# Pairwise wave schedule for the eight units, with the layer-norm variance moved to ScalarE accumulation and two input loads moved to the sync queue

A Trainium2 kernel in raw Bass, reviewed for correctness before it was run.

## The reference

~~~python
import numpy as np
import jax
import jax.numpy as jnp
def _softmax(x, axis=-1):
    return jax.nn.softmax(x, axis=axis)
def _gelu(x):
    return jax.nn.gelu(x, approximate=True)
def _silu(x):
    return jax.nn.silu(x)
def _sigmoid(x):
    return jax.nn.sigmoid(x)
def _layernorm(x, axis=-1, eps=1e-05):
    m = jnp.mean(x, axis=axis, keepdims=True)
    v = jnp.var(x, axis=axis, keepdims=True)
    return (x - m) / jnp.sqrt(v + eps)
def _scatter_add(tgt, idx, src, axis=0):
    return tgt.at[idx].add(src)
def _segment_sum(src, seg, n):
    return jax.ops.segment_sum(src, seg, n)
kernel_name = 'mk_vit_tower_postln_d1_tok_img256_r4_32b039'
def setup_inputs(seed: int=0):
    np.random.seed(seed)
    _w = jnp.asarray
    def _rec_inputs():
        import jax
        import jax.numpy as jnp
        _rk = jax.random.key(seed)
        x = -7.10856e-05 + 0.999911 * jax.random.normal(jax.random.fold_in(_rk, 1), (2, 64, 128, 64), jnp.float32)
        return x
    x = _rec_inputs()
    def _L0_tok_setup():
        import jax, jax.numpy as jnp
        import numpy as np
        PATCH_LEN = 16
        STRIDE = 8
        PAD = 8
        key = jax.random.key(seed)
        k1, k2 = jax.random.split(key)
        x = jax.random.normal(k1, (32, 64, 128, 64), dtype=jnp.float32)
        in_feat = 64 * (PATCH_LEN // 2 + 1) * 2
        W = jax.random.normal(k2, (64, in_feat), dtype=jnp.float32) * 0.02
        return {'x': x, 'W': W}
    _L0_tok_all = _L0_tok_setup()
    _L0_tok_in = {k: v for k, v in _L0_tok_all.items() if k in ('W',)}
    del _L0_tok_all
    def _L0_attn_setup():
        import jax, jax.numpy as jnp
        import numpy as np
        GAMMA = 0.96875
        ROPE_THETA = 10000.0
        def _rope(x):
            B, S, d = x.shape
            inv_freq = 1.0 / ROPE_THETA ** (jnp.arange(0, d, 2, dtype=jnp.float32) / d)
            angles = jnp.arange(S, dtype=jnp.float32)[:, None] * inv_freq[None, :]
            cos = jnp.cos(angles).astype(x.dtype)
            sin = jnp.sin(angles).astype(x.dtype)
            xs = x.reshape(B, S, d // 2, 2)
            x0, x1 = (xs[..., 0], xs[..., 1])
            out = jnp.stack([x0 * cos - x1 * sin, x1 * cos + x0 * sin], axis=-1)
            return out.reshape(B, S, d)
        def _decay_mask(S, dtype):
            n = jnp.arange(S)[:, None]
            m = jnp.arange(S)[None, :]
            diff = n - m
            D = jnp.exp(jnp.maximum(diff, 0).astype(jnp.float32) * np.log(GAMMA))
            return jnp.where(diff >= 0, D, 0.0).astype(dtype)
        key = jax.random.key(seed)
        k1, k2, k3, k4 = jax.random.split(key, 4)
        H = 64
        X = jax.random.normal(k1, (4, 2048, H), dtype=jnp.float32)
        W_Q = jax.random.normal(k2, (H, H), dtype=jnp.float32) / H
        W_K = jax.random.normal(k3, (H, H), dtype=jnp.float32) / H
        W_V = jax.random.normal(k4, (H, H), dtype=jnp.float32) / H
        return {'X': X, 'W_Q': W_Q, 'W_K': W_K, 'W_V': W_V}
    _L0_attn_all = _L0_attn_setup()
    _L0_attn_in = {k: v for k, v in _L0_attn_all.items() if k in ('W_Q', 'W_K', 'W_V')}
    del _L0_attn_all
    def _L0_ffn_setup():
        import jax, jax.numpy as jnp
        import numpy as np
        B, T, IN_DIM = (64, 64, 64)
        HID, OUT_DIM = (128, 64)
        N_LAYERS, N_EXPERTS, N_SHARED = (2, 16, 1)
        key = jax.random.key(seed)
        ks = jax.random.split(key, 10)
        s = 0.02
        x = jax.random.normal(ks[0], (B, T, IN_DIM), dtype=jnp.float32)
        route_id = jax.random.randint(ks[1], (B,), 0, N_EXPERTS)
        Wi = jax.random.normal(ks[2], (HID, IN_DIM), dtype=jnp.float32) * s
        bi = jnp.zeros((HID,), dtype=jnp.float32)
        Wr = jax.random.normal(ks[3], (N_LAYERS, N_EXPERTS, HID, HID), dtype=jnp.float32) * s
        br = jax.random.normal(ks[4], (N_LAYERS, N_EXPERTS, HID), dtype=jnp.float32) * s
        Ws = jax.random.normal(ks[5], (N_LAYERS, N_SHARED, HID, HID), dtype=jnp.float32) * s
        bs = jax.random.normal(ks[6], (N_LAYERS, N_SHARED, HID), dtype=jnp.float32) * s
        Wo = jax.random.normal(ks[7], (OUT_DIM, HID), dtype=jnp.float32) * s
        bo = jnp.zeros((OUT_DIM,), dtype=jnp.float32)
        return {'x': x, 'route_id': route_id, 'Wi': Wi, 'bi': bi, 'Wr': Wr, 'br': br, 'Ws': Ws, 'bs': bs, 'Wo': Wo, 'bo': bo}
    _L0_ffn_all = _L0_ffn_setup()
    _L0_ffn_in = {k: v for k, v in _L0_ffn_all.items() if k in ('route_id', 'Wi', 'bi', 'Wr', 'br', 'Ws', 'bs', 'Wo', 'bo')}
    del _L0_ffn_all
    return {'x': x, 'L0_tok_W': _L0_tok_in['W'], 'L0_attn_W_Q': _L0_attn_in['W_Q'], 'L0_attn_W_K': _L0_attn_in['W_K'], 'L0_attn_W_V': _L0_attn_in['W_V'], 'L0_ffn_route_id': _L0_ffn_in['route_id'], 'L0_ffn_Wi': _L0_ffn_in['Wi'], 'L0_ffn_bi': _L0_ffn_in['bi'], 'L0_ffn_Wr': _L0_ffn_in['Wr'], 'L0_ffn_br': _L0_ffn_in['br'], 'L0_ffn_Ws': _L0_ffn_in['Ws'], 'L0_ffn_bs': _L0_ffn_in['bs'], 'L0_ffn_Wo': _L0_ffn_in['Wo'], 'L0_ffn_bo': _L0_ffn_in['bo']}
def reference(x, L0_tok_W, L0_attn_W_Q, L0_attn_W_K, L0_attn_W_V, L0_ffn_route_id, L0_ffn_Wi, L0_ffn_bi, L0_ffn_Wr, L0_ffn_br, L0_ffn_Ws, L0_ffn_bs, L0_ffn_Wo, L0_ffn_bo):
    import jax
    import jax.numpy as jnp
    def _L0_tok_ref(x, W):
        import jax, jax.numpy as jnp
        import numpy as np
        PATCH_LEN = 16
        STRIDE = 8
        PAD = 8
        B, C, T, V = x.shape
        xp = jnp.pad(x, ((0, 0), (0, 0), (0, PAD), (0, 0)), mode='edge')
        Tp = T + PAD
        N = (Tp - PATCH_LEN) // STRIDE + 1
        idx = jnp.arange(N)[:, None] * STRIDE + jnp.arange(PATCH_LEN)[None, :]
        patches = xp[:, :, idx, :]
        patches = jnp.transpose(patches, (0, 4, 2, 3, 1))
        xf = jnp.fft.rfft(patches, axis=-2, norm='ortho')
        F = xf.shape[-2]
        x_real = xf.real.reshape(B, V, N, F * C)
        x_imag = xf.imag.reshape(B, V, N, F * C)
        x_emb = jnp.concatenate([x_real, x_imag], axis=-1)
        x_emb = x_emb @ W.T
        return x_emb.reshape(B, V * N, -1)
    def _L0_attn_ref(X, W_Q, W_K, W_V):
        import jax, jax.numpy as jnp
        import numpy as np
        GAMMA = 0.96875
        ROPE_THETA = 10000.0
        def _rope(x):
            B, S, d = x.shape
            inv_freq = 1.0 / ROPE_THETA ** (jnp.arange(0, d, 2, dtype=jnp.float32) / d)
            angles = jnp.arange(S, dtype=jnp.float32)[:, None] * inv_freq[None, :]
            cos = jnp.cos(angles).astype(x.dtype)
            sin = jnp.sin(angles).astype(x.dtype)
            xs = x.reshape(B, S, d // 2, 2)
            x0, x1 = (xs[..., 0], xs[..., 1])
            out = jnp.stack([x0 * cos - x1 * sin, x1 * cos + x0 * sin], axis=-1)
            return out.reshape(B, S, d)
        def _decay_mask(S, dtype):
            n = jnp.arange(S)[:, None]
            m = jnp.arange(S)[None, :]
            diff = n - m
            D = jnp.exp(jnp.maximum(diff, 0).astype(jnp.float32) * np.log(GAMMA))
            return jnp.where(diff >= 0, D, 0.0).astype(dtype)
        B, S, _ = X.shape
        D = _decay_mask(S, X.dtype)
        Q = _rope(X @ W_Q)
        K = _rope(X @ W_K)
        V = X @ W_V
        ret = jnp.einsum('bqd,bkd->bqk', Q, K) * D[None]
        return ret @ V
    def _L0_ffn_ref(x, route_id, Wi, bi, Wr, br, Ws, bs, Wo, bo):
        import jax, jax.numpy as jnp
        import numpy as np
        B, T, IN_DIM = (64, 64, 64)
        HID, OUT_DIM = (128, 64)
        N_LAYERS, N_EXPERTS, N_SHARED = (2, 16, 1)
        flat = x.reshape(-1, x.shape[-1])
        n_tok = flat.shape[0]
        route = jnp.repeat(route_id, n_tok // route_id.shape[0])
        h = jax.nn.relu(flat @ Wi.T + bi)
        n_layers, n_experts = (Wr.shape[0], Wr.shape[1])
        for l in range(n_layers):
            shared = (jnp.einsum('nd,shd->snh', h, Ws[l]) + bs[l][:, None, :]).mean(axis=0)
            routed = jnp.zeros_like(h)
            for e in range(n_experts):
                ye = h @ Wr[l, e].T + br[l, e]
                routed = routed + jnp.where((route == e)[:, None], ye, 0.0)
            h = jax.nn.relu(shared + routed + h)
        out = h @ Wo.T + bo
        return out.reshape(*x.shape[:-1], out.shape[-1])
    h = _L0_tok_ref(x, L0_tok_W)
    h = _layernorm(h + _L0_attn_ref(h, L0_attn_W_Q, L0_attn_W_K, L0_attn_W_V), axis=-1)
    h = _layernorm(h + _L0_ffn_ref(h, L0_ffn_route_id, L0_ffn_Wi, L0_ffn_bi, L0_ffn_Wr, L0_ffn_br, L0_ffn_Ws, L0_ffn_bs, L0_ffn_Wo, L0_ffn_bo), axis=-1)
    return h
_drawn_inputs = setup_inputs
def setup_inputs(seed=0):
    import zlib
    import numpy as np
    out = dict(_drawn_inputs(seed))
    spreads = {'L0_ffn_bi': (0.0, 0.499), 'L0_ffn_bo': (0.0, 0.1)}
    factors = {'L0_attn_W_Q': 3.063,
     'L0_attn_W_K': 3.012,
     'L0_attn_W_V': 3.0,
     'L0_ffn_Wi': 2.684,
     'L0_ffn_Wr': 7.03,
     'L0_ffn_br': 8.0,
     'L0_ffn_Ws': 7.127,
     'L0_ffn_bs': 8.0}
    for name, (base, spread) in spreads.items():
        noise = np.random.default_rng([zlib.crc32(name.encode()), seed]).standard_normal(out[name].shape)
        drawn = base * np.exp(spread * noise) if base else spread * noise
        out[name] = jnp.asarray(drawn.astype(out[name].dtype))
    for name, factor in factors.items():
        out[name] = (out[name] * factor).astype(out[name].dtype)
    return out
~~~

## The kernel before

This version passed the check below.

~~~python
from contextlib import ExitStack
import numpy as np
import concourse.bass as bass
from concourse import mybir
ALU = mybir.AluOpType
ACT = mybir.ActivationFunctionType
AX_X = mybir.AxisListType.X
F32 = mybir.dt.float32
I32 = mybir.dt.int32
B, C, T, V = 2, 64, 128, 64
PATCH, STRIDE = 16, 8
NPATCH = T // STRIDE
SEQ = V * NPATCH
RF = 2 * (PATCH // 2 + 1)
D = 64
OS = 4
OG = D // OS
TQ = STRIDE // 2
HB = NPATCH // 2
NT = 2 * B
CH = 128
NCH = SEQ // CH
UC = 2
UB = NCH // UC
NU = B * UB
UT = UC * CH
HID = 128
NL, NE = 2, 16
NG = 64
GT = B * SEQ // NG
CG = CH // GT
UG = UC * CG
GAMMA = 0.96875
THETA = 10000.0
EPS = 1e-5
STATE_DECAY = GAMMA ** CH
PROJ, QKT, SCORE, RET, H1T, IN, L0, L0T, L1, L1T, OUT = range(11)
RING = (IN, L0, L0T, L1, L1T)
LAYER = (L0, L1)
LAYER_T = (L0T, L1T)
NORMS = (RET, OUT)
PACKED = [("wqk", 2 * D), ("wvc", D), ("center", D), ("mask", CH), ("ident", CH), ("wsh", NL * HID),
          ("wvT", 2 * D), ("w_in", HID), ("w_out", HID), ("b_out", CH), ("b_in", 1), ("b_sh", NL),
          ("b_routed", NL * HID), ("expert_ids", 1)]
def packed_at(name):
    at = 0
    for n, w in PACKED:
        if n == name:
            return at, at + w
        at += w
def wave():
    return [(k, s - k) for s in range(NU + OUT) for k in range(OUT, -1, -1) if 0 <= s - k < NU]
def turn(stages, k, u):
    runs = [x for x in wave() if x[0] in stages]
    return runs.index((k, u)) + 1
def constants():
    f = np.arange(PATCH // 2 + 1)[:, None] * np.arange(PATCH)[None, :] * (2 * np.pi / PATCH)
    dft = np.concatenate([np.cos(f), -np.sin(f)]) / np.sqrt(PATCH)
    dft_blocks = np.zeros((OS, RF, OS, PATCH))
    for s in range(OS):
        dft_blocks[s, :, s, :] = dft
    inv_freq = (1.0 / THETA ** (np.arange(0, D, 2, dtype=np.float32) / np.float32(D))).astype(np.float32)
    angle = (np.arange(SEQ, dtype=np.float32)[:, None] * inv_freq[None, :]).astype(np.float64)
    local = np.arange(SEQ) % CH
    decay = np.stack([GAMMA ** (local + 1.0), GAMMA ** (CH - 1.0 - local)], 1)
    cos = decay[:, :, None, None] * np.cos(angle)[:, None, :, None] * np.ones(2)
    sin = decay[:, :, None, None] * np.sin(angle)[:, None, :, None] * np.array([-1.0, 1.0])
    rope = np.stack([cos, sin]).reshape(2, NCH, CH, 2 * D).transpose(2, 0, 1, 3)
    key, query = np.arange(CH)[:, None], np.arange(CH)[None, :]
    center = np.eye(D) - 1.0 / D
    f32 = lambda a: np.ascontiguousarray(a, np.float32)
    return {
        "dft": f32(dft_blocks.reshape(OS * RF, OS * PATCH)),
        "rope": f32(rope),
        "mask": f32(np.where(query >= key, GAMMA ** -float(CH), 0.0)),
        "ident": f32(np.eye(CH)),
        "center": f32(np.concatenate([center, center])),
        "expert_ids": f32(np.arange(NE)[:, None]),
    }
def build(nc, x, w_tok, small, route, w_routedT, rope, out):
    with ExitStack() as ctx:
        def sb(name, shape, dt=F32):
            return ctx.enter_context(nc.sbuf_tensor(name, shape, dt))
        def sem(name):
            return ctx.enter_context(nc.semaphore(name))
        bank = [ctx.enter_context(nc.psum_tensor(f"bank{i}", [128, 512], F32)) for i in range(8)]
        x_sb = sb("x_sb", [128, B, NPATCH, TQ, V])
        wtok_sb = sb("wtok_sb", [OS * RF, OS * PATCH + OG * C])
        small_sb = sb("small_sb", [128, packed_at("expert_ids")[1]])
        rope_sb = sb("rope_sb", [128, 2, NCH, 2 * D])
        route_sb = sb("route_sb", [NE, NG], I32)
        wroute = sb("wroute", [HID, NG, NL, HID])
        def packed(name, rows=128):
            a, b = packed_at(name)
            return small_sb[0:rows, a:b]
        mask, ident = packed("mask"), packed("ident")
        w_qk = packed("wqk")
        w_vh = small_sb[:, packed_at("wvc")[0]:packed_at("center")[1]]
        weff = sb("weff", [128, TQ + 1, 2, D])
        y_sb = sb("y_sb", [128, B, V, NPATCH])
        qk = sb("qk", [128, NU, UC, 2 * D])
        rope_tmp = sb("rope_tmp", [128, 2, UC, 2 * D])
        vh = sb("vh", [128, NU, UC, 2 * D])
        qT = sb("qT", [D, 3, UT])
        kT = sb("kT", [D, 2, UT])
        sT = sb("sT", [128, 2, UC, CH])
        state = sb("state", [D, B * NCH, D])
        hsum = sb("hsum", [128, 2, UC, D])
        sq = sb("sq", [128, 2, UC, D])
        stat = sb("stat", [128, 2 * NU, 3, UC])
        h1 = sb("h1", [128, NU, UC, D])
        h1b = sb("h1b", [128, NU, UC, D])
        h1T = sb("h1T", [D, 2, UT])
        z = sb("z", [128, NL, 2, UC, HID])
        hid = sb("hid", [HID, NL + 1, 2, UT])
        res = sb("res", [128, NU, UC, D])
        onehot = sb("onehot", [NE, NG])
        route_f = sb("route_f", [NE, NG])
        bias = sb("bias", [HID, NL, NG])
        wres = sb("wres", [HID, NL, HID])
        wo_c = sb("wo_c", [HID, D])
        bo_c = sb("bo_c", [128, D])
        wtok_in, x_in = sem("wtok_in"), [sem(f"x_in{i}") for i in range(NT)]
        small_in, rope_in, route_in = sem("small_in"), sem("rope_in"), sem("route_in")
        gathered = [sem(f"gathered{u}") for u in range(NU)]
        stored = sem("stored")
        weff_mm, setup_mm, tok_mm, pad_mm = sem("weff_mm"), sem("setup_mm"), sem("tok_mm"), sem("pad_mm")
        qk_mm, vh_mm, qkT_mm, score_mm = sem("qk_mm"), sem("vh_mm"), sem("qkT_mm"), sem("score_mm")
        norm_mm, h1T_mm, in_mm, layer_mm, layerT_mm = (sem("norm_mm"), sem("h1T_mm"), sem("in_mm"), sem("layer_mm"),
                                                       sem("layerT_mm"))
        weff_done, weff_act, pad_zero, pad_sum = sem("weff_done"), sem("weff_act"), sem("pad_zero"), sem("pad_sum")
        route_cast, onehot_done, wres_done = sem("route_cast"), sem("onehot_done"), sem("wres_done")
        wvc_done, setup_done = sem("wvc_done"), sem("setup_done")
        y_first, y_second, y_pad = sem("y_first"), sem("y_second"), sem("y_pad")
        rope_parts, rope_done, vh_done = sem("rope_parts"), sem("rope_done"), sem("vh_done")
        qT_done, kT_done, masked, state_done = sem("qT_done"), sem("kT_done"), sem("masked"), sem("state_done")
        sum_done, sq_done, ms_done, var_done = sem("sum_done"), sem("sq_done"), sem("ms_done"), sem("var_done")
        sd_done, rstd_done, norm_done, h1b_done = sem("sd_done"), sem("rstd_done"), sem("norm_done"), sem("h1b_done")
        h1T_done, in_done, z_done, biased, relu_done = (sem("h1T_done"), sem("in_done"), sem("z_done"), sem("biased"),
                                                        sem("relu_done"))
        tok_bank = [bank[0], bank[1], bank[6], bank[7]]
        pad_ps = bank[5][:, 0:B * V].rearrange("p (b v) -> p b v", b=B)
        qk_ps = bank[2][:, 0:UC * 2 * D].rearrange("p (c d) -> p c d", c=UC)
        vh_ps = bank[3][:, 0:UC * 2 * D].rearrange("p (c d) -> p c d", c=UC)
        qkT_ps = bank[4][:, 0:UT]
        h1T_ps = bank[4][0:D, UT:2 * UT]
        sT_ps = bank[5][:, 0:UT].rearrange("p (c n) -> p c n", c=UC)
        state_ps = bank[5][0:D, UT:UT + UC * D].rearrange("p (c d) -> p c d", c=UC)
        norm_ps = bank[7][:, 0:UC * D].rearrange("p (c d) -> p c d", c=UC)
        ring_bank = [bank[0], bank[1], bank[6]]
        wvc_ps, woc_ps, boc_ps = bank[4][:, 0:D], bank[4][:, D:2 * D], bank[4][:, 2 * D:3 * D]
        bias_ps = bank[4][:, 3 * D:3 * D + NL * NG].rearrange("p (l g) -> p l g", l=NL)
        def ring(k, u):
            return ring_bank[turn(RING, k, u) % 3][:, 0:UT]
        def states_before(u):
            return (u // UB) * (NCH - 1) + (u % UB) * UC
        def y_chunk(u, c):
            v0 = (u % UB * UC + c) * CH // NPATCH
            return y_sb[:, u // UB, v0:v0 + CH // NPATCH, :].rearrange("p v n -> p (v n)")
        def has_state(u, c):
            return u % UB * UC + c < NCH - 1
        block = ctx.enter_context(nc.Block())
        @block.sync
        def _(sp):
            xv = x.rearrange("b c (k q u) v -> b q c k (u v)", k=NPATCH, q=2)
            sp.dma_start(wtok_sb[:, :], w_tok).then_inc(wtok_in, 16)
            for t in range(NT):
                b, k0 = t // 2, t % 2 * HB
                for q in range(2):
                    dst = x_sb[q * C:(q + 1) * C, b, k0:k0 + HB, :, :].rearrange("p k u v -> p k (u v)")
                    sp.dma_start(dst, xv[b, q, :, k0:k0 + HB, :]).then_inc(x_in[t], 16)
            sp.wait_ge(route_in, 16)
            ids = [sp.alloc_register(f"expert{g}") for g in range(UG)]
            for u in range(NU):
                sp.load(ids, route_sb[0:1, u * UG:(u + 1) * UG])
                for g in range(UG):
                    e = sp.snap(ids[g], min_val=0, max_val=NE - 1)
                    sp.dma_start(wroute[:, u * UG + g, :, :].rearrange("p l h -> p (l h)"),
                                 w_routedT[bass.ds(e, 1), :, :].rearrange("e p n -> p (e n)")).then_inc(gathered[u], 16)
            ov = out.rearrange("b (s c p) d -> (b s) p c d", c=UC, p=CH)
            for u in range(NU):
                sp.wait_ge(norm_done, turn(NORMS, OUT, u))
                sp.dma_start(ov[u], res[:, u, :, :]).then_inc(stored, 16)
            sp.wait_ge(stored, 16 * NU)
        @block.gpsimd
        def _(pool):
            pool.dma_start(route_sb[:, :], route.partition_broadcast(NE)).then_inc(route_in, 16)
            pool.wait_ge(setup_done, 3)
            for u in range(NU):
                pool.wait_ge(norm_done, turn(NORMS, RET, u))
                nc.gpsimd.tensor_tensor(h1b[:, u, :, :], h1[:, u, :, :],
                                        bo_c[:, :].unsqueeze(1).broadcast_to([128, UC, D]), ALU.add).then_inc(h1b_done, 1)
        @block.tensor
        def _(pe):
            mm = nc.tensor.matmul
            pe.wait_ge(wtok_in, 16)
            for g in range(OG):
                w = wtok_sb[:, OS * PATCH + g * C:OS * PATCH + (g + 1) * C]
                last = mm(bank[2 + g // 8][0:C, (g % 8) * 64:(g % 8 + 1) * 64], w, wtok_sb[:, 0:OS * PATCH],
                          start=True, stop=True)
            last.then_inc(weff_mm, 1)
            def tokenize(t):
                b, k0 = t // 2, t % 2 * HB
                pe.wait_ge(x_in[t], 32)
                for u in range(TQ):
                    last = mm(tok_bank[t][:, :], weff[:, u, :, :].rearrange("p h o -> p (h o)"),
                              x_sb[:, b, k0:k0 + HB, u, :], start=(u == 0), stop=(u == TQ - 1))
                last.then_inc(tok_mm, 1)
            def pad(b):
                if b:
                    pe.wait_ge(y_pad, b)
                else:
                    pe.wait_ge(pad_sum, 2)
                mm(pad_ps[:, b, :], weff[:, TQ, :, :].rearrange("p h o -> p (h o)"),
                   x_sb[:, b, NPATCH - 1, TQ - 1, :], start=True, stop=True).then_inc(pad_mm, 1)
            def small_products():
                pe.wait_ge(small_in, 16)
                pe.wait_ge(onehot_done, 1)
                c1 = packed("center", D)
                mm(wvc_ps, packed("wvT", D), c1, start=True, stop=True)
                mm(woc_ps, packed("w_out", D), c1, start=True, stop=True)
                mm(boc_ps, packed("b_out", D), c1, start=True, stop=True)
                for l in range(NL):
                    last = mm(bias_ps[:, l, :], packed("b_routed", NE)[:, l * HID:(l + 1) * HID], onehot[:, :],
                              start=True, stop=True)
                last.then_inc(setup_mm, 1)
            def project(u):
                b = u // UB
                pe.wait_ge(y_first, 2 * b + 2)
                pe.wait_ge(y_second, 2 * b + 2)
                pe.wait_ge(y_pad, b + 1)
                if u:
                    pe.wait_ge(rope_parts, 2 * u)
                for c in range(UC):
                    last = mm(qk_ps[:, c, :], y_chunk(u, c), w_qk, start=True, stop=True)
                last.then_inc(qk_mm, 1)
                if u:
                    pe.wait_ge(vh_done, u)
                else:
                    pe.wait_ge(wvc_done, 1)
                for c in range(UC):
                    last = mm(vh_ps[:, c, :], y_chunk(u, c), w_vh, start=True, stop=True)
                last.then_inc(vh_mm, 1)
            def transpose_qk(u):
                pe.wait_ge(rope_done, u + 1)
                if u:
                    pe.wait_ge(qT_done, u)
                    pe.wait_ge(kT_done, u)
                else:
                    pe.wait_ge(setup_done, 3)
                if u >= 3:
                    pe.wait_ge(h1T_done, u - 2)
                for c in range(UC):
                    last = nc.tensor.transpose(qkT_ps[:, c * CH:(c + 1) * CH], qk[:, u, c, :], ident)
                last.then_inc(qkT_mm, 1)
            def scores(u):
                pe.wait_ge(vh_done, u + 1)
                pe.wait_ge(qT_done, u + 1)
                pe.wait_ge(kT_done, u + 1)
                if u:
                    pe.wait_ge(masked, u)
                    pe.wait_ge(state_done, states_before(u))
                else:
                    pe.wait_ge(y_pad, B)
                for c in range(UC):
                    if has_state(u, c):
                        mm(state_ps[:, c, :], qk[:, u, c, D:2 * D], vh[:, u, c, 0:D], start=True, stop=True)
                for c in range(UC):
                    last = mm(sT_ps[:, c, :], kT[:, u % 2, c * CH:(c + 1) * CH], qT[:, u % 3, c * CH:(c + 1) * CH],
                              start=True, stop=True)
                last.then_inc(score_mm, 1)
            def retention(u):
                pe.wait_ge(masked, u + 1)
                if u:
                    pe.wait_ge(sum_done, turn(NORMS, RET, u) - 1)
                else:
                    pe.wait_ge(y_first, NT)
                    pe.wait_ge(y_second, NT)
                for c in range(UC):
                    i = u % UB * UC + c
                    if i:
                        pe.wait_ge(state_done, states_before(u) + c)
                        mm(norm_ps[:, c, :], qT[:, u % 3, c * CH:(c + 1) * CH], state[:, u // UB * NCH + i - 1, :],
                           start=True, stop=False)
                    last = mm(norm_ps[:, c, :], sT[:, u % 2, c, :], vh[:, u, c, 0:D], start=(i == 0), stop=True)
                last.then_inc(norm_mm, 1)
            def transpose_h1(u):
                pe.wait_ge(norm_done, turn(NORMS, RET, u))
                pe.wait_ge(qT_done, min(NU, u + 3))
                pe.wait_ge(kT_done, min(NU, u + 3))
                if u:
                    pe.wait_ge(h1T_done, u)
                for c in range(UC):
                    last = nc.tensor.transpose(h1T_ps[:, c * CH:(c + 1) * CH], h1[:, u, c, :], ident)
                last.then_inc(h1T_mm, 1)
            def ring_free(k, u):
                n = turn(RING, k, u)
                if n > 3:
                    k0, u0 = [run for run in wave() if run[0] in RING][n - 4]
                    if k0 == IN:
                        pe.wait_ge(in_done, u0 + 1)
                    elif k0 in LAYER:
                        pe.wait_ge(z_done, turn(LAYER, k0, u0))
                    else:
                        pe.wait_ge(biased, turn(LAYER_T, k0, u0))
            def ffn_in(u):
                pe.wait_ge(h1T_done, u + 1)
                ring_free(IN, u)
                mm(ring(IN, u), packed("w_in", D), h1T[:, u % 2, :], start=True, stop=True).then_inc(in_mm, 1)
            def layer(l, k, u):
                if l == 0:
                    pe.wait_ge(in_done, u + 1)
                    pe.wait_ge(gathered[u], 16 * UG)
                    if u == 0:
                        pe.wait_ge(wres_done, 1)
                else:
                    pe.wait_ge(relu_done, turn(LAYER_T, L0T, u))
                ring_free(k, u)
                for c in range(UC):
                    ps, h = ring(k, u)[:, c * HID:(c + 1) * HID], hid[:, l, u % 2, c * CH:(c + 1) * CH]
                    mm(ps, h, wres[:, l, :], start=True, stop=False, skip_group_check=True)
                    for j in range(CG):
                        rows = slice(j * GT, (j + 1) * GT)
                        last = mm(ps[rows, :], h[:, rows], wroute[:, u * UG + c * CG + j, l, :],
                                  start=False, stop=True, skip_group_check=True)
                last.then_inc(layer_mm, 1)
            def layer_transpose(l, k, u):
                pe.wait_ge(z_done, turn(LAYER, LAYER[l], u))
                ring_free(k, u)
                for c in range(UC):
                    last = nc.tensor.transpose(ring(k, u)[:, c * CH:(c + 1) * CH], z[:, l, u % 2, c, :], ident)
                last.then_inc(layerT_mm, 1)
            def ffn_out(u):
                pe.wait_ge(relu_done, turn(LAYER_T, L1T, u))
                pe.wait_ge(sum_done, turn(NORMS, OUT, u) - 1)
                for c in range(UC):
                    last = mm(norm_ps[:, c, :], hid[:, NL, u % 2, c * CH:(c + 1) * CH], wo_c[:, :],
                              start=True, stop=True)
                last.then_inc(norm_mm, 1)
            pe.wait_ge(weff_done, 2)
            pe.wait_ge(weff_act, 2)
            tokenize(0)
            tokenize(1)
            pad(0)
            small_products()
            tokenize(2)
            for k, u in wave():
                if (k, u) == (SCORE, 0):
                    tokenize(3)
                    pad(1)
                if k == PROJ:
                    project(u)
                elif k == QKT:
                    transpose_qk(u)
                elif k == SCORE:
                    scores(u)
                elif k == RET:
                    retention(u)
                elif k == H1T:
                    transpose_h1(u)
                elif k == IN:
                    ffn_in(u)
                elif k in LAYER:
                    layer(LAYER.index(k), k, u)
                elif k in LAYER_T:
                    layer_transpose(LAYER_T.index(k), k, u)
                else:
                    ffn_out(u)
        @block.vector
        def _(dve):
            ve = nc.vector
            ve.memset(weff[:, TQ, :, :], 0.0).then_inc(pad_zero, 1)
            dve.wait_ge(weff_mm, 1)
            src = bank[2][0:C, :].rearrange("p (o h q u) -> p q u h o", h=2, q=2, u=TQ)
            for q in range(2):
                ve.tensor_copy(weff[q * C:(q + 1) * C, 0:TQ, :, 0:D // 2], src[:, q, :, :, :]).then_inc(weff_done, 1)
            dve.wait_ge(weff_act, 2)
            dve.wait_ge(pad_zero, 1)
            for k in range(2):
                src = bank[2 + k][0:C, :].rearrange("p (o h r) -> p o h r", h=2, r=STRIDE)
                ve.tensor_reduce(weff[C:128, TQ, 1, D // 2 * k:D // 2 * (k + 1)], src[:, :, 1, :], AX_X,
                                 ALU.add).then_inc(pad_sum, 1)
            dve.wait_ge(route_in, 16)
            ve.tensor_copy(route_f[:, :], route_sb[:, :]).then_inc(route_cast, 1)
            dve.wait_ge(route_cast, 1)
            dve.wait_ge(small_in, 16)
            ve.tensor_scalar(onehot[:, :], route_f[:, :], packed("expert_ids", NE), None,
                             ALU.is_equal).then_inc(onehot_done, 1)
            ve.tensor_tensor(wres[:, :, :], packed("wsh").rearrange("p (l h) -> p l h", l=NL),
                             ident.unsqueeze(1).broadcast_to([HID, NL, HID]), ALU.add).then_inc(wres_done, 1)
            def second_part(t):
                b = t // 2
                dve.wait_ge(tok_mm, t + 1)
                src = tok_bank[t][C:128, :].rearrange("p (k v) -> p v k", k=HB)
                if t % 2:
                    ve.tensor_copy(y_sb[C:128, b, :, HB - 1:NPATCH - 1], src).then_inc(y_second, 1)
                else:
                    ve.tensor_copy(y_sb[C:128, b, :, 0:HB - 1], src[:, :, 1:HB]).then_inc(y_second, 1)
            def padding(b):
                dve.wait_ge(pad_mm, b + 1)
                ve.tensor_copy(y_sb[C:128, b, :, NPATCH - 1], pad_ps[C:128, b, :]).then_inc(y_pad, 1)
            def small_copies():
                dve.wait_ge(setup_mm, 1)
                ve.tensor_copy(packed("wvc"), wvc_ps).then_inc(wvc_done, 1)
                ve.tensor_copy(wo_c[:, :], woc_ps).then_inc(setup_done, 1)
                ve.tensor_copy(bo_c[:, :], boc_ps).then_inc(setup_done, 1)
                ve.tensor_tensor(bias[:, :, :], bias_ps, packed("b_sh").unsqueeze(2).broadcast_to([HID, NL, NG]),
                                 ALU.add).then_inc(setup_done, 1)
            def rotate(u):
                i = u % UB * UC
                cos, sin = rope_sb[:, 0, i:i + UC, :], rope_sb[:, 1, i:i + UC, :]
                dve.wait_ge(qk_mm, u + 1)
                if u == 0:
                    dve.wait_ge(rope_in, 16)
                ve.tensor_tensor(qk[:, u, :, :], qk_ps, cos, ALU.mult).then_inc(rope_parts, 1)
                if u >= 2:
                    dve.wait_ge(rope_done, u - 1)
                pairs = qk_ps.rearrange("p c (i two) -> p (c i) two", two=2)[:, :, ::-1]
                ve.tensor_tensor(rope_tmp[:, u % 2, :, :].rearrange("p c (i two) -> p (c i) two", two=2), pairs,
                                 sin.rearrange("p c (i two) -> p (c i) two", two=2), ALU.mult).then_inc(rope_parts, 1)
                dve.wait_ge(rope_parts, 2 * u + 2)
                ve.tensor_tensor(qk[:, u, :, :], qk[:, u, :, :], rope_tmp[:, u % 2, :, :],
                                 ALU.add).then_inc(rope_done, 1)
            def keys(u):
                dve.wait_ge(qkT_mm, u + 1)
                if u >= 2:
                    dve.wait_ge(score_mm, u - 1)
                ve.tensor_copy(kT[:, u % 2, :], qkT_ps[D:2 * D, :]).then_inc(kT_done, 1)
            def mask_scores(u):
                dve.wait_ge(score_mm, u + 1)
                if u >= 2:
                    dve.wait_ge(norm_mm, turn(NORMS, RET, u - 2))
                ve.tensor_tensor(sT[:, u % 2, :, :], sT_ps, mask.unsqueeze(1).broadcast_to([128, UC, CH]),
                                 ALU.mult).then_inc(masked, 1)
                for c in range(UC):
                    s = u // UB * NCH + u % UB * UC + c
                    if not has_state(u, c):
                        continue
                    if s % NCH == 0:
                        ve.tensor_copy(state[:, s, :], state_ps[:, c, :]).then_inc(state_done, 1)
                    else:
                        dve.wait_ge(state_done, states_before(u) + c)
                        ve.scalar_tensor_tensor(state[:, s, :], state[:, s - 1, :], STATE_DECAY, state_ps[:, c, :],
                                                ALU.mult, ALU.add).then_inc(state_done, 1)
            def norm_sum(k, u):
                n = turn(NORMS, k, u)
                dve.wait_ge(norm_mm, n)
                if k == RET:
                    residual = vh[:, u, :, D:2 * D]
                    dve.wait_ge(vh_done, u + 1)
                else:
                    residual = h1b[:, u, :, :]
                    dve.wait_ge(h1b_done, u + 1)
                ve.tensor_tensor(hsum[:, n % 2, :, :], norm_ps, residual, ALU.add).then_inc(sum_done, 1)
            def norm_var(k, u):
                n = turn(NORMS, k, u)
                dve.wait_ge(sq_done, n)
                ve.tensor_reduce(stat[:, n - 1, 0, :], sq[:, n % 2, :, :], AX_X, ALU.add).then_inc(ms_done, 1)
                dve.wait_ge(ms_done, n)
                ve.tensor_scalar(stat[:, n - 1, 0, :], stat[:, n - 1, 0, :], EPS, None, ALU.add).then_inc(var_done, 1)
            def norm_scale(k, u):
                n = turn(NORMS, k, u)
                dve.wait_ge(sd_done, n)
                ve.reciprocal(stat[:, n - 1, 2, :], stat[:, n - 1, 1, :]).then_inc(rstd_done, 1)
                dve.wait_ge(rstd_done, n)
                ve.tensor_tensor((h1 if k == RET else res)[:, u, :, :], hsum[:, n % 2, :, :],
                                 stat[:, n - 1, 2, :].unsqueeze(2).broadcast_to([128, UC, D]),
                                 ALU.mult).then_inc(norm_done, 1)
            def add_bias(l, k, u):
                dve.wait_ge(layerT_mm, turn(LAYER_T, k, u))
                if u >= 2 and l == 0:
                    dve.wait_ge(layer_mm, turn(LAYER, L1, u - 2))
                if u >= 2 and l == 1:
                    dve.wait_ge(norm_mm, turn(NORMS, OUT, u - 2))
                b_g = bias[:, l, u * UG:(u + 1) * UG].unsqueeze(2).broadcast_to([HID, UG, GT])
                ve.tensor_tensor(hid[:, 1 + l, u % 2, :].rearrange("p (g t) -> p g t", g=UG),
                                 ring(k, u).rearrange("p (g t) -> p g t", g=UG), b_g, ALU.add).then_inc(biased, 1)
            second_part(0)
            second_part(1)
            padding(0)
            small_copies()
            second_part(2)
            for k, u in wave():
                if (k, u) == (SCORE, 0):
                    second_part(3)
                    padding(1)
                if k == PROJ:
                    rotate(u)
                elif k == QKT:
                    keys(u)
                elif k == SCORE:
                    mask_scores(u)
                elif k in NORMS:
                    norm_sum(k, u)
                    norm_var(k, u)
                    norm_scale(k, u)
                elif k in LAYER_T:
                    add_bias(LAYER_T.index(k), k, u)
        @block.scalar
        def _(act):
            se = nc.scalar
            act.dma_start(small_sb[:, :], small).then_inc(small_in, 16)
            act.dma_start(rope_sb[:, :, :, :], rope).then_inc(rope_in, 16)
            act.wait_ge(weff_mm, 1)
            src = bank[3][0:C, :].rearrange("p (o h q u) -> p q u h o", h=2, q=2, u=TQ)
            for q in range(2):
                se.copy(weff[q * C:(q + 1) * C, 0:TQ, :, D // 2:D], src[:, q, :, :, :]).then_inc(weff_act, 1)
            def first_part(t):
                act.wait_ge(tok_mm, t + 1)
                k0 = t % 2 * HB
                se.copy(y_sb[0:C, t // 2, :, k0:k0 + HB],
                        tok_bank[t][0:C, :].rearrange("p (k v) -> p v k", k=HB)).then_inc(y_first, 1)
            def values(u):
                act.wait_ge(vh_mm, u + 1)
                se.copy(vh[:, u, :, :], vh_ps).then_inc(vh_done, 1)
            def queries(u):
                act.wait_ge(qkT_mm, u + 1)
                if u >= 3:
                    act.wait_ge(norm_mm, turn(NORMS, RET, u - 3))
                se.copy(qT[:, u % 3, :], qkT_ps[0:D, :]).then_inc(qT_done, 1)
            def norm(k, u):
                n = turn(NORMS, k, u)
                act.wait_ge(sum_done, n)
                if n > 2:
                    act.wait_ge(ms_done, n - 2)
                se.activation(sq[:, n % 2, :, :], hsum[:, n % 2, :, :], ACT.Square,
                              scale=1.0 / D ** 0.5).then_inc(sq_done, 1)
                act.wait_ge(var_done, n)
                se.activation(stat[:, n - 1, 1, :], stat[:, n - 1, 0, :], ACT.Sqrt).then_inc(sd_done, 1)
            def copy_h1T(u):
                act.wait_ge(h1T_mm, u + 1)
                if u >= 2:
                    act.wait_ge(in_mm, u - 1)
                se.copy(h1T[:, u % 2, :], h1T_ps).then_inc(h1T_done, 1)
            def relu_in(u):
                act.wait_ge(in_mm, u + 1)
                if u >= 2:
                    act.wait_ge(layer_mm, turn(LAYER, L0, u - 2))
                se.activation(hid[:, 0, u % 2, :], ring(IN, u), ACT.Relu, bias=packed("b_in")).then_inc(in_done, 1)
            def copy_z(l, k, u):
                act.wait_ge(layer_mm, turn(LAYER, k, u))
                if u >= 2:
                    act.wait_ge(layerT_mm, turn(LAYER_T, LAYER_T[l], u - 2))
                se.copy(z[:, l, u % 2, :, :], ring(k, u).rearrange("p (c h) -> p c h", c=UC)).then_inc(z_done, 1)
            def relu(l, k, u):
                act.wait_ge(biased, turn(LAYER_T, k, u))
                h = hid[:, 1 + l, u % 2, :]
                se.activation(h, h, ACT.Relu).then_inc(relu_done, 1)
            first_part(0)
            first_part(1)
            first_part(2)
            act.wait_ge(small_in, 16)
            for k, u in wave():
                if (k, u) == (SCORE, 0):
                    first_part(3)
                if k == PROJ:
                    values(u)
                elif k == QKT:
                    queries(u)
                elif k in NORMS:
                    norm(k, u)
                elif k == H1T:
                    copy_h1T(u)
                elif k == IN:
                    relu_in(u)
                elif k in LAYER:
                    copy_z(LAYER.index(k), k, u)
                elif k in LAYER_T:
                    relu(LAYER_T.index(k), k, u)
def kernel(x, L0_tok_W, L0_attn_W_Q, L0_attn_W_K, L0_attn_W_V, L0_ffn_route_id, L0_ffn_Wi, L0_ffn_bi,
           L0_ffn_Wr, L0_ffn_br, L0_ffn_Ws, L0_ffn_bs, L0_ffn_Wo, L0_ffn_bo):
    import concourse.bacc as bacc
    from concourse.bass_utils import run_bass_kernel_spmd
    a = lambda t: np.asarray(t)
    tables = constants()
    w_qk = np.concatenate([a(L0_attn_W_Q), a(L0_attn_W_K)], 1)
    parts = {
        "wqk": np.concatenate([w_qk, w_qk], 0),
        "center": tables["center"],
        "mask": tables["mask"],
        "ident": tables["ident"],
        "wsh": a(L0_ffn_Ws)[:, 0].transpose(2, 0, 1).reshape(HID, NL * HID),
        "wvT": np.concatenate([a(L0_attn_W_V).T] * 2, 1),
        "w_in": a(L0_ffn_Wi).T,
        "w_out": a(L0_ffn_Wo),
        "b_out": np.broadcast_to(a(L0_ffn_bo)[:, None], (D, CH)),
        "b_in": a(L0_ffn_bi)[:, None],
        "b_sh": a(L0_ffn_bs)[:, 0].T,
        "b_routed": a(L0_ffn_br).transpose(1, 0, 2).reshape(NE, NL * HID),
        "expert_ids": tables["expert_ids"],
    }
    small = np.zeros((128, packed_at("expert_ids")[1]), np.float32)
    for name, p in parts.items():
        c0, c1 = packed_at(name)
        small[0:p.shape[0], c0:c1] = p
    arrays = {
        "x": a(x),
        "w_tok": np.concatenate([tables["dft"], a(L0_tok_W).reshape(OG, OS, RF, C).transpose(1, 2, 0, 3)
                                 .reshape(OS * RF, OG * C)], 1),
        "small": small,
        "route": a(L0_ffn_route_id),
        "w_routedT": a(L0_ffn_Wr).transpose(1, 3, 0, 2).reshape(NE, HID, NL * HID),
        "rope": tables["rope"],
    }
    arrays = {k: np.ascontiguousarray(v) for k, v in arrays.items()}
    nc = bacc.Bacc("TRN2", target_bir_lowering=False, num_devices=1)
    aps = {k: nc.dram_tensor(k, v.shape, mybir.dt.from_np(v.dtype), kind="ExternalInput").ap()
           for k, v in arrays.items()}
    aps["out"] = nc.dram_tensor("out", (B, SEQ, D), F32, kind="ExternalOutput").ap()
    build(nc, **aps)
    r = run_bass_kernel_spmd(nc, [arrays], core_ids=[0])
    return r.results[0]["out"]
~~~

## The change

The software pipeline now starts units two at a time through a `START` table, so each stage runs for a pair of units back to back and the wave shrinks to 14 steps. The query ring `qT` grows to `QTS = 4` slots, and the waits that keep the two halves of bank 4 apart are derived from the schedule by a new helper, `ran`. The variance is taken on ScalarE by `Square` with `accum_out`, and epsilon enters as the bias of `Sqrt`, which removes two VectorE instructions and two handoffs per norm. The loads of `small` and `rope` move to the sync queue, between the token loads.

~~~diff
--- before.py
+++ after.py
@@ -28,14 +28,16 @@
 NL, NE = 2, 16
 NG = 64
 GT = B * SEQ // NG
 CG = CH // GT
+QTS = 4
 UG = UC * CG
 GAMMA = 0.96875
 THETA = 10000.0
 EPS = 1e-5
 STATE_DECAY = GAMMA ** CH
 PROJ, QKT, SCORE, RET, H1T, IN, L0, L0T, L1, L1T, OUT = range(11)
+START = (0, 0, 1, 1, 2, 2, 3, 3)
 RING = (IN, L0, L0T, L1, L1T)
 LAYER = (L0, L1)
 LAYER_T = (L0T, L1T)
 NORMS = (RET, OUT)
@@ -48,12 +50,16 @@
         if n == name:
             return at, at + w
         at += w
 def wave():
-    return [(k, s - k) for s in range(NU + OUT) for k in range(OUT, -1, -1) if 0 <= s - k < NU]
+    return [(k, u) for s in range(START[-1] + OUT + 1) for k in range(OUT, -1, -1) for u in range(NU)
+            if START[u] + k == s]
 def turn(stages, k, u):
     runs = [x for x in wave() if x[0] in stages]
     return runs.index((k, u)) + 1
+def ran(stage, k, u):
+    runs = wave()
+    return sum(x[0] == stage for x in runs[:runs.index((k, u))])
 def constants():
     f = np.arange(PATCH // 2 + 1)[:, None] * np.arange(PATCH)[None, :] * (2 * np.pi / PATCH)
     dft = np.concatenate([np.cos(f), -np.sin(f)]) / np.sqrt(PATCH)
     dft_blocks = np.zeros((OS, RF, OS, PATCH))
@@ -100,9 +106,9 @@
         y_sb = sb("y_sb", [128, B, V, NPATCH])
         qk = sb("qk", [128, NU, UC, 2 * D])
         rope_tmp = sb("rope_tmp", [128, 2, UC, 2 * D])
         vh = sb("vh", [128, NU, UC, 2 * D])
-        qT = sb("qT", [D, 3, UT])
+        qT = sb("qT", [D, QTS, UT])
         kT = sb("kT", [D, 2, UT])
         sT = sb("sT", [128, 2, UC, CH])
         state = sb("state", [D, B * NCH, D])
         hsum = sb("hsum", [128, 2, UC, D])
@@ -113,8 +119,9 @@
         h1T = sb("h1T", [D, 2, UT])
         z = sb("z", [128, NL, 2, UC, HID])
         hid = sb("hid", [HID, NL + 1, 2, UT])
         res = sb("res", [128, NU, UC, D])
+        eps_sb = sb("eps_sb", [128, 1])
         onehot = sb("onehot", [NE, NG])
         route_f = sb("route_f", [NE, NG])
         bias = sb("bias", [HID, NL, NG])
         wres = sb("wres", [HID, NL, HID])
@@ -133,9 +140,9 @@
         wvc_done, setup_done = sem("wvc_done"), sem("setup_done")
         y_first, y_second, y_pad = sem("y_first"), sem("y_second"), sem("y_pad")
         rope_parts, rope_done, vh_done = sem("rope_parts"), sem("rope_done"), sem("vh_done")
         qT_done, kT_done, masked, state_done = sem("qT_done"), sem("kT_done"), sem("masked"), sem("state_done")
-        sum_done, sq_done, ms_done, var_done = sem("sum_done"), sem("sq_done"), sem("ms_done"), sem("var_done")
+        sum_done, var_done, eps_set = sem("sum_done"), sem("var_done"), sem("eps_set")
         sd_done, rstd_done, norm_done, h1b_done = sem("sd_done"), sem("rstd_done"), sem("norm_done"), sem("h1b_done")
         h1T_done, in_done, z_done, biased, relu_done = (sem("h1T_done"), sem("in_done"), sem("z_done"), sem("biased"),
                                                         sem("relu_done"))
         tok_bank = [bank[0], bank[1], bank[6], bank[7]]
@@ -168,8 +175,12 @@
                 b, k0 = t // 2, t % 2 * HB
                 for q in range(2):
                     dst = x_sb[q * C:(q + 1) * C, b, k0:k0 + HB, :, :].rearrange("p k u v -> p k (u v)")
                     sp.dma_start(dst, xv[b, q, :, k0:k0 + HB, :]).then_inc(x_in[t], 16)
+                if t == 1:
+                    sp.dma_start(small_sb[:, :], small).then_inc(small_in, 16)
+                if t == 2:
+                    sp.dma_start(rope_sb[:, :, :, :], rope).then_inc(rope_in, 16)
             sp.wait_ge(route_in, 16)
             ids = [sp.alloc_register(f"expert{g}") for g in range(UG)]
             for u in range(NU):
                 sp.load(ids, route_sb[0:1, u * UG:(u + 1) * UG])
@@ -247,10 +258,10 @@
                     pe.wait_ge(qT_done, u)
                     pe.wait_ge(kT_done, u)
                 else:
                     pe.wait_ge(setup_done, 3)
-                if u >= 3:
-                    pe.wait_ge(h1T_done, u - 2)
+                if ran(H1T, QKT, u):
+                    pe.wait_ge(h1T_done, ran(H1T, QKT, u))
                 for c in range(UC):
                     last = nc.tensor.transpose(qkT_ps[:, c * CH:(c + 1) * CH], qk[:, u, c, :], ident)
                 last.then_inc(qkT_mm, 1)
             def scores(u):
@@ -265,9 +276,9 @@
                 for c in range(UC):
                     if has_state(u, c):
                         mm(state_ps[:, c, :], qk[:, u, c, D:2 * D], vh[:, u, c, 0:D], start=True, stop=True)
                 for c in range(UC):
-                    last = mm(sT_ps[:, c, :], kT[:, u % 2, c * CH:(c + 1) * CH], qT[:, u % 3, c * CH:(c + 1) * CH],
+                    last = mm(sT_ps[:, c, :], kT[:, u % 2, c * CH:(c + 1) * CH], qT[:, u % QTS, c * CH:(c + 1) * CH],
                               start=True, stop=True)
                 last.then_inc(score_mm, 1)
             def retention(u):
                 pe.wait_ge(masked, u + 1)
@@ -279,16 +290,16 @@
                 for c in range(UC):
                     i = u % UB * UC + c
                     if i:
                         pe.wait_ge(state_done, states_before(u) + c)
-                        mm(norm_ps[:, c, :], qT[:, u % 3, c * CH:(c + 1) * CH], state[:, u // UB * NCH + i - 1, :],
+                        mm(norm_ps[:, c, :], qT[:, u % QTS, c * CH:(c + 1) * CH], state[:, u // UB * NCH + i - 1, :],
                            start=True, stop=False)
                     last = mm(norm_ps[:, c, :], sT[:, u % 2, c, :], vh[:, u, c, 0:D], start=(i == 0), stop=True)
                 last.then_inc(norm_mm, 1)
             def transpose_h1(u):
                 pe.wait_ge(norm_done, turn(NORMS, RET, u))
-                pe.wait_ge(qT_done, min(NU, u + 3))
-                pe.wait_ge(kT_done, min(NU, u + 3))
+                pe.wait_ge(qT_done, ran(QKT, H1T, u))
+                pe.wait_ge(kT_done, ran(QKT, H1T, u))
                 if u:
                     pe.wait_ge(h1T_done, u)
                 for c in range(UC):
                     last = nc.tensor.transpose(h1T_ps[:, c * CH:(c + 1) * CH], h1[:, u, c, :], ident)
@@ -369,8 +380,9 @@
         @block.vector
         def _(dve):
             ve = nc.vector
             ve.memset(weff[:, TQ, :, :], 0.0).then_inc(pad_zero, 1)
+            ve.memset(eps_sb[:, :], EPS).then_inc(eps_set, 1)
             dve.wait_ge(weff_mm, 1)
             src = bank[2][0:C, :].rearrange("p (o h q u) -> p q u h o", h=2, q=2, u=TQ)
             for q in range(2):
                 ve.tensor_copy(weff[q * C:(q + 1) * C, 0:TQ, :, 0:D // 2], src[:, q, :, :, :]).then_inc(weff_done, 1)
@@ -451,14 +463,8 @@
                 else:
                     residual = h1b[:, u, :, :]
                     dve.wait_ge(h1b_done, u + 1)
                 ve.tensor_tensor(hsum[:, n % 2, :, :], norm_ps, residual, ALU.add).then_inc(sum_done, 1)
-            def norm_var(k, u):
-                n = turn(NORMS, k, u)
-                dve.wait_ge(sq_done, n)
-                ve.tensor_reduce(stat[:, n - 1, 0, :], sq[:, n % 2, :, :], AX_X, ALU.add).then_inc(ms_done, 1)
-                dve.wait_ge(ms_done, n)
-                ve.tensor_scalar(stat[:, n - 1, 0, :], stat[:, n - 1, 0, :], EPS, None, ALU.add).then_inc(var_done, 1)
             def norm_scale(k, u):
                 n = turn(NORMS, k, u)
                 dve.wait_ge(sd_done, n)
                 ve.reciprocal(stat[:, n - 1, 2, :], stat[:, n - 1, 1, :]).then_inc(rstd_done, 1)
@@ -491,17 +497,14 @@
                 elif k == SCORE:
                     mask_scores(u)
                 elif k in NORMS:
                     norm_sum(k, u)
-                    norm_var(k, u)
                     norm_scale(k, u)
                 elif k in LAYER_T:
                     add_bias(LAYER_T.index(k), k, u)
         @block.scalar
         def _(act):
             se = nc.scalar
-            act.dma_start(small_sb[:, :], small).then_inc(small_in, 16)
-            act.dma_start(rope_sb[:, :, :, :], rope).then_inc(rope_in, 16)
             act.wait_ge(weff_mm, 1)
             src = bank[3][0:C, :].rearrange("p (o h q u) -> p q u h o", h=2, q=2, u=TQ)
             for q in range(2):
                 se.copy(weff[q * C:(q + 1) * C, 0:TQ, :, D // 2:D], src[:, q, :, :, :]).then_inc(weff_act, 1)
@@ -514,20 +517,19 @@
                 act.wait_ge(vh_mm, u + 1)
                 se.copy(vh[:, u, :, :], vh_ps).then_inc(vh_done, 1)
             def queries(u):
                 act.wait_ge(qkT_mm, u + 1)
-                if u >= 3:
-                    act.wait_ge(norm_mm, turn(NORMS, RET, u - 3))
-                se.copy(qT[:, u % 3, :], qkT_ps[0:D, :]).then_inc(qT_done, 1)
+                if u >= QTS:
+                    act.wait_ge(norm_mm, turn(NORMS, RET, u - QTS))
+                se.copy(qT[:, u % QTS, :], qkT_ps[0:D, :]).then_inc(qT_done, 1)
             def norm(k, u):
                 n = turn(NORMS, k, u)
                 act.wait_ge(sum_done, n)
-                if n > 2:
-                    act.wait_ge(ms_done, n - 2)
-                se.activation(sq[:, n % 2, :, :], hsum[:, n % 2, :, :], ACT.Square,
-                              scale=1.0 / D ** 0.5).then_inc(sq_done, 1)
-                act.wait_ge(var_done, n)
-                se.activation(stat[:, n - 1, 1, :], stat[:, n - 1, 0, :], ACT.Sqrt).then_inc(sd_done, 1)
+                for c in range(UC):
+                    se.activation(sq[:, n % 2, c, :], hsum[:, n % 2, c, :], ACT.Square, scale=1.0 / D ** 0.5,
+                                  accum_out=stat[:, n - 1, 0, c:c + 1]).then_inc(var_done, 1)
+                act.wait_ge(var_done, UC * n)
+                se.activation(stat[:, n - 1, 1, :], stat[:, n - 1, 0, :], ACT.Sqrt, bias=eps_sb[:, 0:1]).then_inc(sd_done, 1)
             def copy_h1T(u):
                 act.wait_ge(h1T_mm, u + 1)
                 if u >= 2:
                     act.wait_ge(in_mm, u - 1)
@@ -549,8 +551,9 @@
             first_part(0)
             first_part(1)
             first_part(2)
             act.wait_ge(small_in, 16)
+            act.wait_ge(eps_set, 1)
             for k, u in wave():
                 if (k, u) == (SCORE, 0):
                     first_part(3)
                 if k == PROJ:
~~~

## The check

The check is the build for the chip, then a run in the instruction-level simulator with its race detector on. The run must end, and the outputs must be finite and agree with the reference within bounds. The ways it can end:

A. it passes
B. a data race: two accesses to the same memory (SBUF, PSUM or DRAM) that nothing orders, a PSUM bank conflict among them
C. a semaphore race: a wait that different increments can meet, or an increment or clear that is not ordered with a wait and can change what the wait sees
D. deadlock or hang: instructions wait on each other for ever, whether the build finds the cycle, the simulator stops, or the run times out
E. NaN or inf turns up in an output or on the way
F. wrong values: finite, but they differ from the reference by more than the check allows
G. a read of memory that was never written or still holds another tile's data, or an access out of bounds
H. the build refuses the kernel: no space, an operand or instruction that the hardware rules do not allow, or a check of the builder such as low-precision accumulation
I. the chip stops the program with an error

## The review, before the run

**Schedule.** NU = 8 and START[-1] + OUT = 13, so `range(START[-1] + OUT + 1)` includes the last step. Each stage runs its units in ascending order, so counts of the form `u + 1` stay valid. Each step runs later stages first: step 3 is RET0,1, SCORE2,3, QKT4,5, PROJ6,7. Projections of batch 1 begin at step 2, after `tokenize(3)` and `pad(1)`.

**qT.** `queries(4)` overwrites slot 0, last read by `retention(0)`. It waits `norm_mm >= turn(NORMS, RET, 0)` = 1, and RET0 precedes QKT4 on TensorE. Three slots would deadlock: `queries(4)` would wait for RET1, which is still fine, but `queries(5)` would wait for RET2, a step later. Four is exactly enough.

**Two-slot buffers.** A pair fills both slots, so consumers must come first.
- kT: `keys(2)` waits `score_mm >= 1`; SCORE0,1 precede QKT2.
- sT: `mask_scores(2)` waits `norm_mm >= 1`; RET0,1 precede SCORE2.
- h1T: `copy_h1T(2)` waits `in_mm >= 1`; IN0,1 precede H1T2.
- hid[0]: `relu_in(2)` waits `layer_mm >= 1`.
- hid[1]: `add_bias(0, L0T, 2)` waits `layer_mm >= 5`, which is L1 of unit 0.
- hid[2]: L1T2 waits `norm_mm >= 9`, which is OUT0.
- z: `copy_z` of L0 unit 2 waits `layerT_mm >= 1`.

**Bank 4.** `qkT_ps` and `h1T_ps` share it. H1T0 and H1T1 wait for `qT_done` and `kT_done` at 6, H1T2 onward at 8. QKT0 to QKT5 need no H1T wait, and QKT6,7 wait `h1T_done >= 2`. Every earlier read is covered both ways. Setup reads are closed by `setup_done >= 3`.

**Other banks.** Bank 2 is freed by `rope_parts >= 2u` and bank 3 by `vh_done >= u`. Bank 5 is freed by `masked` and `states_before`: 2 before unit 1, 7 before unit 4, because unit 3 makes one state. Bank 7 is freed by `sum_done`, and by `y_first`/`y_second` at 4 before its first norm.

**FFN ring.** Forty runs use three banks, and each waits for the consumer three turns back. IN3 (turn 6) waits `z_done >= 1`, L0_3 (10) waits `biased >= 1`, IN7 (20) waits `z_done >= 7`, L0T7 (34) waits `z_done >= 13`. In each case the consumer's own waits name TensorE work issued earlier. The list in `ring_free` is the same one `turn` uses.

**Norm chain.** RET u is turn u+1 and OUT u is u+9. `norm` increments `var_done` twice per turn and waits `UC * n`, so `Sqrt` sees both sums. Only ScalarE increments it. `hsum[n % 2]` is rewritten at n+2; `norm_scale(n)` waited `sd_done >= n`, which follows the `Square` reads. `sq` has no reader any more, and ScalarE's own `var_done` wait in turn n comes before the rewrite of its slot at n+2, so dropping the `ms_done` wait is safe. `stat` is unique per turn. `eps_sb` is set on VectorE, and ScalarE waits `eps_set` before the wave.

**Numerics.** `Square` with scale 1/8 sums to the mean square over 64 centered values. `Sqrt` adds epsilon as its bias. The result matches the earlier formula, in fp32.

**Loads.** `small` and `rope` sit on the sync queue with no wait ahead of them. Readers still wait `small_in` and `rope_in`, each incremented once by 16. The register loads and gathers follow unchanged.

**Space.** About 184 KiB per partition by count, inside the roughly 208 KiB the Trainium skill gives as usable in "SBUF — State Buffer".

**Least trust.** `accum_out=stat[:, n - 1, 0, c:c + 1]` relies on the sum starting afresh for each instruction, since `stat` is never cleared. It also relies on the increment coming after the accumulator has been written. If the old contents were read, it would be a read of memory that was never written; if the increment came early, the `Sqrt` read would race. The code waits on the semaphore rather than on engine order, which is the right form.

Chances: A 0.89, B 0.03, C 0.01, D 0.02, E 0.01, F 0.02, G 0.01, H 0.01, I 0.00.

Forecast: A

## The result

The version passed the check.

## Why

The version before the change passed the same check, so only the new order, the `qT` ring, the norm chain and the moved loads carried risk. No run shown leaves out just one of these. Each slip below is worked from the code and marked "not run".

**Order of a pair.** `START` puts stage k of unit u at step START[u] + k, and each step runs later stages first. Step 3 is RET0,1, SCORE2,3, QKT4,5, PROJ6,7. The consumer of a two-slot buffer is therefore issued before the stage that refills it: SCORE0,1 before QKT2 (`kT`), RET0,1 before SCORE2 (`sT`), IN0,1 before H1T2 (`h1T`).

**qT.** `queries(4)` refills slot 0 after `act.wait_ge(norm_mm, turn(NORMS, RET, u - QTS))`, here a count of 1. RET0 stands ahead of QKT4 on TensorE, so the wait can be met.

With three slots (not run), `queries(3)` on ScalarE at step 2 would come before `values(4)` and would wait for RET0. On TensorE, `project(5)` at step 2 comes before RET0 at step 3. It waits `vh_done` at 5, which `values(4)` supplies. ScalarE would hold TensorE and TensorE would hold ScalarE.

**Bank 4.** `qkT_ps` and `h1T_ps` lie in one bank. `ran(H1T, QKT, u)` gives 0 for QKT0 to QKT5 and 2 for QKT6,7. `ran(QKT, H1T, u)` gives 6 for H1T0,1 and 8 from H1T2 on. These are exactly the runs that precede each transpose in the new order.

Had the old line `pe.wait_ge(h1T_done, u - 2)` stayed (not run), QKT3 at step 2 would wait for the copy of H1T0. That transpose is issued on the same TensorE queue at step 4, behind the wait, so the kernel would stop.

**Norm chain.** Each `Square` writes one column of `stat` and raises `var_done`, so turn n ends at 2n. `act.wait_ge(var_done, UC * n)` lets `Sqrt` start only after both sums. ScalarE alone raises it, in turn order. A wait for `n` (not run) would let the first turn's `Sqrt` go after one of the two sums.

`sq` has no reader left, and ScalarE's own `var_done` wait in turn n comes before the rewrite of its slot two turns later, so the dropped `ms_done` wait has nothing left to protect. `hsum[n % 2]` is rewritten two turns later, after `norm_scale` waited `sd_done`, which follows both `Square` reads.

**Numbers.** Scale 1/8 squared over 64 centered values gives the mean square, and `bias=eps_sb[:, 0:1]` adds epsilon before the root, as the removed `tensor_scalar` did. `stat` is never cleared. The simulator fills unwritten memory with NaN, so a sum that began from old contents would not have given finite, agreeing outputs.

**FFN ring.** `ring_free` and `turn` use the same `wave()`, so both followed the new order. Turn 34 (L0T7) waits for the reader of turn 31 (L1 of unit 4), `z_done` at 13.

**Loads.** `small` and `rope` sit on the sync queue ahead of `sp.wait_ge(route_in, 16)`, with no wait before them and one increment of 16 each.

**Not settled.** The pass does not say whether any wait is redundant. The old counts for H1T0,1, which were 3 and 4, might have been covered through engine order. Whether the change made the kernel faster is not shown.

## On a chip

A chip run would still have to show that the increment on a `Square` with `accum_out` comes after the accumulator is written: the Trainium skill's "VectorE: DVE Perf Modes" reports a ScalarE accumulator output read stale by the next instruction without a semaphore, and names a semaphore as a cure, which the code has. The error of the table-based `Sqrt` on the chip is also open, since "ScalarE: Activation LUTs" gives it a loose budget. Nothing shown is a chip run.

## The review in hindsight

The forecast was right. What decided it was counting the new order out: step 3 as "RET0,1, SCORE2,3, QKT4,5, PROJ6,7", then checking the waits on the shared buffers and banks against that list. The bank 4 counts (6, 8 and 2) and the ring examples (turns 6, 10, 20 and 34) follow from `wave()` as stated.

One side argument is flawed. The review says three `qT` slots would deadlock because "`queries(5)` would wait for RET2, a step later". The stop would come earlier: `queries(3)` at step 2 would wait for RET0 at step 3. That sentence began its count at unit 4, where the four-slot ring first wraps, although a three-slot ring wraps at unit 3. It also did not show why a late RET0 closes a cycle, which needs `project(5)` waiting for `values(4)` behind `queries(3)`. The conclusion that four slots are needed stands, and the forecast did not rest on the detail.

The place named for least trust, `accum_out` into an uncleared `stat`, was a fair choice, and the finite, agreeing outputs and the absence of a race report answer it for the simulator.

## What to carry to other kernels

When a pipeline's order changes, list the new order and recompute every wait written as a unit offset; a count derived from the schedule, as `ran` does, follows the order, while one such as `u - 2` does not. For each ring, start at the first unit that wraps and check that the consumer each refill waits for is issued before anything that depends on that refill, directly or by waiting for work queued behind it. When a reduction moves into an accumulator output, put a wait or an explicit drain before the next instruction that reads it, even on the same engine, and where each accumulating instruction raises the semaphore, count one increment for each.
